# A change to a kernel

A Trainium2 kernel in Tile. Each change is traced through the code before it is run; then its result is given, and at the end why.

## The inputs

From the reference program:

~~~python
kernel_name = 'mk_macaron_d2_jaxref_r8_3ea459'
~~~

The reference program's inputs, by name, type and shape:

~~~text
L0_attn_hidden_states: float32 [4, 512, 256]
L0_attn_Wq: float32 [256, 256]
L0_attn_Wk: float32 [256, 256]
L0_attn_Wv: float32 [256, 256]
L0_attn_Wo: float32 [256, 256]
L0_ffn_wq_gate: int32 [704, 256]
L0_ffn_s_gate: float32 [704]
L0_ffn_wq_up: int32 [704, 256]
L0_ffn_s_up: float32 [704]
L0_ffn_wq_down: int32 [256, 704]
L0_ffn_s_down: float32 [256]
L1_attn_Wq: float32 [256, 256]
L1_attn_Wkv: float32 [256, 128]
L1_attn_Wo: float32 [256, 256]
L1_attn_bo: float32 [256]
L1_ffn_w1: float32 [704, 256]
L1_ffn_w2: float32 [704, 256]
L1_ffn_w3: float32 [256, 704]
~~~

## The kernel

This version passes the check below.

~~~python
import math
from contextlib import ExitStack
import numpy as np
import concourse.bass as bass
import concourse.tile as tile
from concourse import mybir
from concourse.masks import make_identity
from concourse._compat import with_exitstack
F32 = mybir.dt.float32
FR = mybir.dt.float32r
BF = mybir.dt.bfloat16
I32 = mybir.dt.int32
AF = mybir.ActivationFunctionType
ALU = mybir.AluOpType
AX = mybir.AxisListType
PSUM = bass.MemoryType.PSUM
NB = 4
T = 512
NC = 4
D = 256
HID = 704
NMT = 11
EPS_LN = 1e-5
EPS_Q = 1e-8
NEG = -1e30
VS = 17
def merge(main, side):
    out, j = [], 0
    for i, f in enumerate(main):
        out.append(f)
        want = (i + 1) * len(side) // len(main)
        while j < want:
            out.append(side[j])
            j += 1
    out.extend(side[j:])
    return out
@with_exitstack
def macaron(ctx, tc, x, gu0, wd0, s0, sd0, wa0, wq1, wk1, wv1, wo1, bo1, gu1, wd1,
            cs, krow, qrow, out):
    nc = tc.nc
    V, S, G, PE, SY = nc.vector, nc.scalar, nc.gpsimd, nc.tensor, nc.sync
    con = ctx.enter_context(tc.tile_pool(name="con", bufs=1))
    wrk = ctx.enter_context(tc.tile_pool(name="wrk", bufs=2))
    drp = ctx.enter_context(tc.tile_pool(name="drp", bufs=2, space=bass.MemoryType.DRAM))
    pmm = ctx.enter_context(tc.tile_pool(name="pmm", bufs=3, space=PSUM))
    psc = ctx.enter_context(tc.tile_pool(name="psc", bufs=2, space=PSUM))
    pov = ctx.enter_context(tc.tile_pool(name="pov", bufs=1, space=PSUM))
    X = [con.tile([128, NC, D], F32, name=f"X{b}") for b in range(NB)]
    def load_x(b):
        SY.dma_start(X[b], x[b].rearrange("(c p) d -> p c d", p=128))
    load_x(0)
    ident = con.tile([128, 128], F32, name="ident")
    make_identity(nc, ident)
    identb = con.tile([128, 128], BF, name="identb")
    V.tensor_copy(identb, ident)
    mask = con.tile([128, 128], BF, name="mask")
    G.memset(mask, 0.0)
    G.affine_select(mask, mask, pattern=[[-1, 128]], compare_op=ALU.is_ge, fill=NEG,
                    base=0, channel_multiplier=1)
    maskT = con.tile([128, 128], BF, name="maskT")
    G.memset(maskT, 0.0)
    G.affine_select(maskT, maskT, pattern=[[1, 128]], compare_op=ALU.is_ge, fill=NEG,
                    base=0, channel_multiplier=-1)
    ones = con.tile([128, 128], F32, name="ones")
    G.memset(ones, 1.0)
    pw = con.tile([128, NC], F32, name="pw")
    G.memset(pw, -0.5)
    GU = [con.tile([128, 2, NMT * 128], FR, name=f"GU{i}") for i in range(2)]
    WD = [con.tile([128, 6, D], FR, name=f"WD{i}") for i in range(2)]
    s0t = con.tile([128, 12], F32, name="s0t")
    sgh = con.tile([128, 6], F32, name="sgh")
    sgu = con.tile([128, 6], F32, name="sgu")
    sdt = con.tile([128, D], F32, name="sdt")
    def load_ffn0():
        S.dma_start(s0t, s0)
        S.dma_start(sdt, sd0.rearrange("(o d) -> o d", o=1).to_broadcast([128, D]))
        V.tensor_scalar(sgh, s0t[:, 0:6], 0.5, None, ALU.mult)
        V.tensor_tensor(sgu, s0t[:, 0:6], s0t[:, 6:12], ALU.mult)
        G.tensor_scalar(sdt, sdt, 0.25, None, ALU.mult)
        for k in range(2):
            w = wrk.tile([128, NMT * 128], I32, tag="P", name=f"gus{k}", bufs=3)
            (SY if k else S).dma_start(w, gu0[:, k])
            V.tensor_scalar(GU[0][:, k], w, -128.0, None, ALU.add)
        w = wrk.tile([128, 6, D], I32, tag="P", name="wds", bufs=3)
        S.dma_start(w, wd0)
        G.tensor_scalar(WD[0], w, -128.0, None, ALU.add)
    def load_ffn1():
        ws = []
        for k in range(2):
            w = wrk.tile([128, NMT * 128], F32, tag="P", name=f"gu1s{k}", bufs=3)
            SY.dma_start(w, gu1[:, k])
            ws.append(w)
        wd = wrk.tile([128, 6, D], F32, tag="P", name="wd1s", bufs=3)
        SY.dma_start(wd, wd1)
        ab = con.tile([128, 50], F32, name="absum")
        G.memset(ab, 0.0)
        for k in range(2):
            V.tensor_reduce(ab[:, k * 10:k * 10 + 10],
                            ws[k][:, 0:1280].rearrange("p (m c) -> p m c", c=128),
                            AX.X, ALU.add, apply_absolute_value=True)
            V.tensor_reduce(ab[:, 20 + 2 * k:22 + 2 * k],
                            ws[k][:, 1280:1408].rearrange("p (m c) -> p m c", c=64),
                            AX.X, ALU.add, apply_absolute_value=True)
        V.tensor_reduce(ab[:, 24:34], wd[:, 0:5].rearrange("p k (h c) -> p k h c", c=128),
                        AX.X, ALU.add, apply_absolute_value=True)
        V.tensor_reduce(ab[0:64, 34:36], wd[0:64, 5].rearrange("p (h c) -> p h c", c=128),
                        AX.X, ALU.add, apply_absolute_value=True)
        sm = con.tile([128, 4], F32, name="abs3")
        abr = ab[:, 0:24].rearrange("p (m two) -> p two m", two=2)
        V.tensor_reduce(sm[:, 0:2], abr, AX.X, ALU.add)
        V.tensor_reduce(sm[:, 2:3], ab[:, 24:36], AX.X, ALU.add)
        pg = pmm.tile([128, 512], F32, tag="mm", name="pgam")
        PE.matmul(pg[:, 0:3], ones, sm[:, 0:3], start=True, stop=True)
        thr = con.tile([128, 6], F32, name="thr")
        V.tensor_scalar(thr[:, 0:3], pg[:, 0:3], 1.0 / (HID * D), EPS_Q, ALU.mult, ALU.add)
        V.tensor_scalar(thr[:, 3:6], thr[:, 0:3], -0.5, None, ALU.mult)
        V.tensor_scalar(thr[:, 0:3], thr[:, 0:3], 0.5, None, ALU.mult)
        def quant(dst, src, i, nm):
            a = wrk.tile([128, 512], F32, tag="tmp", name=nm, bufs=5)
            shp = src.shape
            n = int(np.prod(shp[1:]))
            av = a[:, :n]
            if len(shp) == 3:
                av = av.rearrange("p (m c) -> p m c", c=shp[2])
            V.tensor_scalar(av, src, thr[:, 3 + i:4 + i], None, ALU.is_lt)
            V.scalar_tensor_tensor(dst, src, thr[:, i:i + 1], av, ALU.is_gt, ALU.subtract)
        for k in range(2):
            for i in range(2):
                for m0, m1 in ((0, 3), (3, 5)):
                    sl = ws[k][:, 0:1280].rearrange("p (m two c) -> p two m c", two=2, c=128)
                    dl = GU[1][:, k, 0:1280].rearrange("p (m two c) -> p two m c", two=2, c=128)
                    quant(dl[:, i, m0:m1], sl[:, i, m0:m1], i, f"qa{k}{i}{m0}")
                c0 = 1280 + 64 * i
                quant(GU[1][:, k, c0:c0 + 64], ws[k][:, c0:c0 + 64], i, f"qb{k}{i}")
        for j in range(3):
            quant(WD[1][:, 2 * j:2 * j + 2], wd[:, 2 * j:2 * j + 2], 2, f"qd{j}")
    def split(dst, src, nm):
        S.copy(dst[0], src)
        V.tensor_tensor(dst[1], src, dst[0].bitcast(F32), ALU.subtract)
    cst = con.tile([128, 2, T], F32, name="cst")
    bot = con.tile([128, D], F32, name="bot")
    WA = {}
    def load_attn0():
        S.dma_start(cst, cs)
        WA[0] = []
        for h in range(4):
            w = wrk.tile([128, 2, D], F32, tag="P", name=f"wa0s{h}", bufs=3)
            S.dma_start(w, wa0[:, h])
            d = con.tile([128, 2, 2, D], FR, tag=f"wa{h}", name=f"wa0{h}", bufs=1)
            split([d[:, i] for i in range(2)], w, f"a0{h}")
            WA[0].append(d)
    def load_attn1():
        SY.dma_start(bot, bo1.rearrange("(o d) -> o d", o=1).to_broadcast([128, D]))
        WA[1] = []
        for h, (src, n) in enumerate(((wq1, D), (wk1, 64), (wv1, 64), (wo1, D))):
            w = wrk.tile([128, 2, n], F32, tag="P", name=f"w1s{h}", bufs=3)
            SY.dma_start(w, src)
            d = con.tile([128, 2, 2, n], FR, tag=f"wa{h}", name=f"wa1{h}", bufs=1)
            split([d[:, i] for i in range(2)], w, f"a1{h}")
            WA[1].append(d)
    Qs = [con.tile([128, 8, T], BF, name=f"Qs{i}") for i in range(2)]
    Ks = [con.tile([128, 8, T], BF, name=f"Ks{i}") for i in range(2)]
    VA = [con.tile([128, NC, 16 * VS + 16], F32, name=f"VA{i}") for i in range(2)]
    for v in VA:
        G.memset(v, 0.0)
        G.memset(v[:, :, 0:16 * VS].rearrange("p c (h e) -> p c h e", e=VS)[:, :, :, 16:17], 1.0)
    def layernorm(b, tag):
        xh = wrk.tile([128, 2, T], FR, tag="xh", name=f"xh{tag}")
        xl = wrk.tile([128, 2, T], FR, tag="xl", name=f"xl{tag}")
        mv = wrk.tile([128, NC, 2], F32, tag="mv", name=f"mv{tag}")
        rs = wrk.tile([128, NC], F32, tag="rs", name=f"rs{tag}")
        xn = [None] * NC
        def stats():
            for c in range(NC):
                bs = wrk.tile([128, 6], F32, tag="bs", name=f"bs{tag}{c}", bufs=4)
                V.bn_stats(bs, X[b][:, c])
                V.bn_aggr(mv[:, c], bs)
            G.tensor_scalar(rs, mv[:, :, 1], EPS_LN, None, ALU.add)
            G.tensor_tensor(rs, rs, pw, ALU.pow)
        def norm():
            for c in range(NC):
                xn[c] = wrk.tile([128, D], F32, tag="xn", name=f"xn{tag}{c}", bufs=4)
                G.tensor_scalar(xn[c], X[b][:, c], mv[:, c, 0:1], rs[:, c:c + 1],
                                ALU.subtract, ALU.mult)
        def tr(k):
            def f():
                p = pmm.tile([128, T], F32, tag="mm", name=f"lt{tag}{k}")
                for c in range(NC):
                    PE.transpose(p[:, c * 128:(c + 1) * 128], xn[c][:, k * 128:(k + 1) * 128], ident)
                S.copy(xh[:, k], p)
                V.tensor_tensor(xl[:, k], p, xh[:, k].bitcast(F32), ALU.subtract)
            return f
        return [stats, norm, tr(0), tr(1)], xh, xl
    def ffn(L, b, tag, last=False):
        th, xh, xl = layernorm(b, tag)
        hh = wrk.tile([128, 5, T], FR, tag="hh", name=f"hh{tag}", bufs=1)
        hl = wrk.tile([128, 5, T], FR, tag="hl", name=f"hl{tag}", bufs=1)
        h5 = wrk.tile([128, T], FR, tag="h5", name=f"h5{tag}", bufs=1)
        def mtile(m):
            p = pmm.tile([128, T], F32, tag="mm", name=f"p{tag}_{m}")
            n = 0
            for xx in (xh, xl):
                for k in range(2):
                    PE.matmul(p, GU[L][:, k, m * 128:(m + 1) * 128], xx[:, k],
                              start=n == 0, stop=n == 3)
                    n += 1
            return p
        def act(i):
            def f():
                if i < 5:
                    pg = mtile(2 * i)
                    pu = mtile(2 * i + 1)
                    r = 128
                    g, u = pg, pu
                else:
                    p = mtile(10)
                    r = 64
                    g, u = p[0:64], p[64:128]
                t = wrk.tile([128, T], F32, tag="tmp", name=f"t{tag}_{i}", bufs=5)[0:r]
                h = wrk.tile([128, T], F32, tag="tmp", name=f"h{tag}_{i}", bufs=5)[0:r]
                if L == 0:
                    a = wrk.tile([128, T], F32, tag="tmp", name=f"a{tag}_{i}", bufs=5)[0:r]
                    S.activation(t, g, AF.Tanh, scale=sgh[0:r, i:i + 1])
                    V.scalar_tensor_tensor(a, t, 1.0, g, ALU.add, ALU.mult)
                    V.scalar_tensor_tensor(h, a, sgu[0:r, i:i + 1], u, ALU.mult, ALU.mult)
                else:
                    S.activation(t, g, AF.Tanh, scale=0.5)
                    V.scalar_tensor_tensor(h, t, 1.0, u, ALU.add, ALU.mult)
                if i < 5:
                    S.copy(hh[:, i], h)
                    G.tensor_tensor(hl[:, i], h, hh[:, i].bitcast(F32), ALU.subtract)
                else:
                    S.copy(h5[0:64], h)
                    V.tensor_tensor(h5[64:128], h, h5[0:64].bitcast(F32), ALU.subtract)
            return f
        def down(c2):
            def f():
                p = pmm.tile([128, 2, D], F32, tag="mm", name=f"d{tag}_{c2}")
                for cc in range(2):
                    c = 2 * c2 + cc
                    ts = slice(c * 128, (c + 1) * 128)
                    lst = [(hh[:, i, ts], i) for i in range(5)] + [(hl[:, i, ts], i) for i in range(5)]
                    lst.append((h5[:, ts], 5))
                    for n, (l, i) in enumerate(lst):
                        PE.matmul(p[:, cc], l, WD[L][:, i], start=n == 0, stop=n == 10)
                xv = X[b][:, 2 * c2:2 * c2 + 2]
                if L == 0:
                    t = wrk.tile([128, 2, D], F32, tag="tmp", name=f"dt{tag}_{c2}", bufs=5)
                    V.tensor_tensor(t, p, sdt.unsqueeze(1).to_broadcast([128, 2, D]), ALU.mult)
                    G.tensor_tensor(xv, xv, t, ALU.add)
                else:
                    V.scalar_tensor_tensor(xv, p, 0.25, xv, ALU.mult, ALU.add)
                if last:
                    SY.dma_start(out[b, 256 * c2:256 * c2 + 256].rearrange("(c p) d -> p c d", p=128), xv)
            return f
        return th + [act(i) for i in (5, 0, 1, 2, 3, 4)] + [down(0), down(1)]
    def attn(L, b, tag):
        th, xh, xl = layernorm(b, tag)
        va = VA[b % 2]
        mr = 96 if L == 0 else 105
        Wq, Wk, Wv, Wo = [[w[:, i] for i in range(2)] for w in WA[L]]
        NV, nvh = (D, 16) if L == 0 else (64, 4)
        def proj(W, m0, M, nm):
            p = pmm.tile([128, T], F32, tag="mm", name=nm)
            n = 0
            for i, xx in ((0, xh), (1, xh), (0, xl)):
                for k in range(2):
                    PE.matmul(p[0:M], W[i][:, k, m0:m0 + M], xx[:, k], start=n == 0, stop=n == 5)
                    n += 1
            return p[0:M]
        def tmp(nm):
            return wrk.tile([128, T], F32, tag="tmp", name=nm + tag, bufs=5)
        def parts(src, dr, nm):
            M = src.shape[0]
            pt = wrk.tile([128, 3, T], BF, tag="tb", name=nm + tag, bufs=3)[0:M]
            r = tmp(nm + "r")[0:M]
            S.copy(pt[:, 0], src)
            V.tensor_tensor(r, src, pt[:, 0], ALU.subtract)
            S.copy(pt[:, 1], r)
            G.tensor_tensor(pt[:, 2], r, pt[:, 1], ALU.subtract)
            SY.dma_start(dr.rearrange("i d h t -> (d h) i t"), pt)
        def fill(dst, dr, nh, which):
            for h0 in range(0, nh, 8):
                n = min(8, nh)
                for blk, i in enumerate({"q": (0, 0, 1, 0, 2, 1), "k": (0, 1, 0, 2, 0, 1)}[which]):
                    SY.dma_start(dst[h0 // 8][blk * 16:blk * 16 + 16, 0:n], dr[i, :, h0:h0 + n])
        def dram(nh, nm):
            return drp.tile([3, 16, nh, T], BF, tag=f"dr{nm}{nh}", name=f"dr{nm}{tag}")
        def rope(W, dst, which):
            def f():
                pa = proj(W, 0, 128, f"pa{which}{tag}")
                pb = proj(W, 128, 128, f"pb{which}{tag}")
                t1, t2, t3, t4 = [tmp(f"r{which}{i}") for i in range(4)]
                cos, sin = cst[:, 0], cst[:, 1]
                V.tensor_tensor(t1, pa, cos, ALU.mult)
                V.tensor_tensor(t4, pa, sin, ALU.mult)
                V.tensor_tensor(t2, pb, sin, ALU.mult)
                V.tensor_tensor(t3, pb, cos, ALU.mult)
                G.tensor_tensor(t1, t1, t2, ALU.subtract)
                G.tensor_tensor(t3, t3, t4, ALU.add)
                dr = dram(16, which)
                parts(t1, dr[:, 0:8], f"ra{which}")
                parts(t3, dr[:, 8:16], f"rc{which}")
                fill(dst, dr, 16, which)
            return f
        def q1():
            dr = dram(16, "q")
            for j in range(2):
                parts(proj(Wq, j * 128, 128, f"pq{j}{tag}"), dr[:, 8 * j:8 * j + 8], f"q{j}")
            fill(Qs, dr, 16, "q")
        def k1():
            dr = dram(4, "k")
            parts(proj(Wk, 0, 64, f"pk{tag}"), dr, "k")
            fill(Ks, dr, 4, "k")
        def kconst():
            for i in range(2):
                if L == 0:
                    G.dma_start(Ks[i][96:98], krow[6:8].unsqueeze(1).to_broadcast([2, 8, T]))
                else:
                    if i == 0:
                        G.dma_start(Ks[0][96:107, 0:4], krow.unsqueeze(1).to_broadcast([11, 4, T]))
                    G.dma_start(Qs[i][96:105], qrow[:, 8 * i:8 * i + 8])
        def vproj(c2):
            def f():
                p = pmm.tile([128, 2, NV], F32, tag="mm", name=f"pv{c2}{tag}")
                for cc in range(2):
                    ts = slice((2 * c2 + cc) * 128, (2 * c2 + cc + 1) * 128)
                    n = 0
                    for i, xx in ((0, xh), (1, xh), (0, xl)):
                        for k in range(2):
                            PE.matmul(p[:, cc], xx[:, k, ts], Wv[i][:, k], start=n == 0, stop=n == 5)
                            n += 1
                dv = va[:, 2 * c2:2 * c2 + 2, 0:nvh * VS].rearrange("p c (h e) -> p c h e", e=VS)
                S.copy(dv[:, :, :, 0:16], p.rearrange("p c (h e) -> p c h e", e=16))
            return f
        def kst(h):
            return (Ks[h // 8], h % 8) if L == 0 else (Ks[0], h % 4)
        def pass1(g):
            half, p0 = g // 2, 4 * (g % 2)
            mx = wrk.tile([128, 4, NC], F32, tag="mx", name=f"mx{g}{tag}")
            def unit(c, hs, N):
                def f():
                    p = psc.tile([128, 2 * T], F32, tag="s", name=f"s1_{g}{c}{hs[0]}{tag}")
                    st = N if len(hs) == 4 else T
                    for i, h in enumerate(hs):
                        kt, ki = kst(4 * g + h)
                        PE.matmul(p[:, i * st:i * st + N], Qs[half][0:mr, p0 + h, c * 128:(c + 1) * 128],
                                  kt[0:mr, ki, 0:N], start=True, stop=False)
                        PE.matmul(p[:, i * st + N - 128:i * st + N], identb, mask, start=False, stop=True)
                    n = len(hs)
                    V.tensor_reduce(mx[:, hs[0]:hs[0] + n, c],
                                    p[:, 0:n * st].rearrange("p (a n) -> p a n", n=st)[:, :, 0:N],
                                    AX.X, ALU.max, negate=True)
                return f
            def fin():
                mh = wrk.tile([128, 2, 4, NC], BF, tag="mh", name=f"mh{g}{tag}")
                V.tensor_copy(mh[:, 0], mx)
                V.tensor_tensor(mh[:, 1], mx, mh[:, 0], ALU.subtract)
                pt = pmm.tile([128, T], BF, tag="mm", name=f"mt{g}{tag}")
                PE.transpose(pt[0:32, 0:128], mh.rearrange("p l h c -> p (l h c)"), identb)
                mt = wrk.tile([32, 128], BF, tag="mt", name=f"mts{g}{tag}")
                V.tensor_copy(mt, pt[0:32, 0:128])
                SY.dma_start(Qs[half][mr:mr + 2, p0:p0 + 4], mt)
            us = [unit(0, (0, 1, 2, 3), 128), unit(1, (0, 1, 2, 3), 256)]
            for c in (2, 3):
                us += [unit(c, (0, 1), 128 * (c + 1)), unit(c, (2, 3), 128 * (c + 1))]
            return us + [fin]
        ctxt = wrk.tile([128, NC, D], F32, tag="ctx", name=f"ctx{tag}", bufs=1)
        def pass2(g):
            half, p0 = g // 2, 4 * (g % 2)
            nr = mr + 2
            o = [None]
            def unit(kc):
                def f():
                    N = T - 128 * kc
                    P = wrk.tile([128, 4 * T], F32, tag="P", name=f"P{g}{kc}{tag}", bufs=3)
                    P = P[:, 0:4 * N].rearrange("p (h n) -> p h n", h=4)
                    st = T if kc < 2 else N
                    for hs in (((0, 1), (2, 3)) if kc < 2 else ((0, 1, 2, 3),)):
                        p = psc.tile([128, 2 * T], F32, tag="s", name=f"s2_{g}{kc}{hs[0]}{tag}")
                        for i, h in enumerate(hs):
                            kt, ki = kst(4 * g + h)
                            PE.matmul(p[:, i * st:i * st + N], kt[0:nr, ki, kc * 128:(kc + 1) * 128],
                                      Qs[half][0:nr, p0 + h, kc * 128:T], start=True, stop=False)
                            PE.matmul(p[:, i * st:i * st + 128], identb, maskT, start=False, stop=True)
                        n = len(hs)
                        S.activation(P[:, hs[0]:hs[0] + n],
                                     p[:, 0:n * st].rearrange("p (a n) -> p a n", n=st)[:, :, 0:N],
                                     AF.Exp, scale=0.25)
                    if kc == 0:
                        o[0] = pov.tile([128, T], F32, tag="o", name=f"o{g}{tag}")
                    for h in range(4):
                        hv = 4 * g + h if L == 0 else h
                        PE.matmul(o[0][32 * h:32 * h + 32, kc * 128:T],
                                  va[:, kc, hv * VS:hv * VS + 32], P[:, h],
                                  start=kc == 0, stop=kc == 3)
                return f
            def fin():
                oT = wrk.tile([128, T], F32, tag="oT", name=f"oT{g}{tag}", bufs=1)
                S.copy(oT, o[0])
                pt = pmm.tile([128, NC, 4, 32], F32, tag="mm", name=f"ot{g}{tag}")
                for c in range(NC):
                    PE.transpose(pt[:, c].rearrange("p i e -> p (i e)"), oT[:, c * 128:(c + 1) * 128], ident)
                ri = wrk.tile([128, NC, 4, 1], F32, tag="ri", name=f"ri{g}{tag}")
                V.reciprocal(ri, pt[:, :, :, 16:17])
                V.tensor_tensor(ctxt[:, :, 64 * g:64 * g + 64].rearrange("p c (i e) -> p c i e", e=16),
                                pt[:, :, :, 0:16], ri.to_broadcast([128, NC, 4, 16]), ALU.mult)
            return [unit(kc) for kc in range(NC)] + [fin]
        ch = wrk.tile([128, 2, T], FR, tag="xh", name=f"ch{tag}")
        cl = wrk.tile([128, 2, T], FR, tag="xl", name=f"cl{tag}")
        def ctr(k):
            def f():
                p = pmm.tile([128, T], F32, tag="mm", name=f"ct{k}{tag}")
                for c in range(NC):
                    PE.transpose(p[:, c * 128:(c + 1) * 128], ctxt[:, c, k * 128:(k + 1) * 128], ident)
                S.copy(ch[:, k], p)
                V.tensor_tensor(cl[:, k], p, ch[:, k].bitcast(F32), ALU.subtract)
            return f
        def oproj(c2):
            def f():
                p = pmm.tile([128, 2, D], F32, tag="mm", name=f"po{c2}{tag}")
                for cc in range(2):
                    ts = slice((2 * c2 + cc) * 128, (2 * c2 + cc + 1) * 128)
                    n = 0
                    for i, xx in ((0, ch), (1, ch), (0, cl)):
                        for k in range(2):
                            PE.matmul(p[:, cc], xx[:, k, ts], Wo[i][:, k], start=n == 0, stop=n == 5)
                            n += 1
                xv = X[b][:, 2 * c2:2 * c2 + 2]
                if L == 1:
                    G.tensor_tensor(xv, xv, bot.unsqueeze(1).to_broadcast([128, 2, D]), ALU.add)
                V.tensor_tensor(xv, xv, p, ALU.add)
            return f
        pre = list(th)
        if b == 0:
            pre.append(kconst)
        if L == 0:
            pre += [rope(Wq, Qs, "q"), rope(Wk, Ks, "k")]
        else:
            pre += [q1, k1]
        pre += [vproj(0), vproj(1)]
        seq = pre + pass1(0)
        for g in range(4):
            seq += merge(pass2(g), pass1(g + 1) if g < 3 else [])
            if g % 2:
                seq.append(ctr(g // 2))
        return seq + [oproj(0), oproj(1)]
    load_ffn0()
    for b in range(1, NB):
        load_x(b)
    def run(lst):
        for f in lst:
            f()
    def F(L, b, s):
        return ffn(L, b, f"f{L}{s}{b}", last=(L == 1 and s == 1))
    def A(L, b):
        return attn(L, b, f"a{L}{b}")
    run(F(0, 0, 0))
    load_attn0()
    load_ffn1()
    slots = [
        (lambda: A(0, 0), lambda: F(0, 1, 0)),
        (lambda: A(0, 1), lambda: F(0, 2, 0) + F(0, 0, 1)),
        (lambda: A(0, 2), lambda: F(0, 3, 0) + F(1, 0, 0) + F(0, 1, 1)),
        (lambda: A(0, 3), lambda: F(1, 1, 0) + F(0, 2, 1)),
        (lambda: A(1, 0), lambda: F(1, 2, 0) + F(0, 3, 1)),
        (lambda: A(1, 1), lambda: F(1, 3, 0) + F(1, 0, 1)),
        (lambda: A(1, 2), lambda: F(1, 1, 1)),
        (lambda: A(1, 3), lambda: F(1, 2, 1)),
    ]
    for i, (a, f) in enumerate(slots):
        if i == 4:
            load_attn1()
        run(merge(a(), f()))
    run(F(1, 3, 1))
def _chunks(w, k):
    return np.ascontiguousarray(w.reshape(k, 128, w.shape[1]).transpose(1, 0, 2))
def _gate_up(wg, wu):
    g, u = wg.T, wu.T
    cols = []
    for i in range(5):
        cols += [g[:, 128 * i:128 * i + 128], u[:, 128 * i:128 * i + 128]]
    cols += [g[:, 640:704], u[:, 640:704]]
    return _chunks(np.concatenate(cols, axis=1), 2)
def _down(wd):
    w = wd.T
    return _chunks(np.concatenate([w, w[640:704]], axis=0), 6)
def _parts(v):
    out = []
    v = v.astype(np.float32).astype(np.float64)
    for _ in range(3):
        m, e = np.frexp(v)
        out.append(np.ldexp(np.rint(m * 256.0) / 256.0, e).astype(np.float32))
        v = v - out[-1]
    return out
def kernel(**inputs):
    import concourse.bacc as _bacc
    from concourse.bass_utils import run_bass_kernel_spmd as _run
    I = {k: np.asarray(v) for k, v in inputs.items()}
    wg, wu, wd = I["L0_ffn_wq_gate"], I["L0_ffn_wq_up"], I["L0_ffn_wq_down"]
    s0 = np.zeros((128, 12), np.float32)
    for i, s in enumerate((I["L0_ffn_s_gate"], I["L0_ffn_s_up"])):
        for m in range(6):
            v = s[128 * m:128 * m + 128]
            s0[:len(v), 6 * i + m] = v
    perm = np.array([h * 16 + e for e in range(16) for h in range(16)])
    kperm = np.array([g * 16 + e for e in range(16) for g in range(4)])
    wa0 = np.stack([
        _chunks(I["L0_attn_Wq"].T[:, perm], 2),
        _chunks(I["L0_attn_Wk"].T[:, perm], 2),
        _chunks(I["L0_attn_Wv"].T, 2),
        _chunks(I["L0_attn_Wo"].T, 2)], axis=1)
    wkv = I["L1_attn_Wkv"]
    wq1, wo1 = _chunks(I["L1_attn_Wq"][:, perm], 2), _chunks(I["L1_attn_Wo"], 2)
    wk1, wv1 = _chunks(wkv[:, kperm], 2), _chunks(wkv[:, 64:], 2)
    half = np.arange(0, 16, 2, dtype=np.float32) / np.float32(16)
    inv = (np.float32(1.0) / np.power(np.float32(10000.0), half)).astype(np.float32)
    fr = np.arange(T, dtype=np.float32)[None, :] * inv[:, None]
    cs = np.stack([np.repeat(np.cos(fr), 16, axis=0), np.repeat(np.sin(fr), 16, axis=0)], axis=1).astype(np.float32)
    start = 2.0 ** (-2.0 ** (-(np.log2(16) - 3.0)))
    slopes = np.array([start ** (i + 1) for i in range(16)], np.float32)
    pos = np.arange(T, dtype=np.float32)
    one = np.ones(T, np.float32)
    hi, lo = (pos >= 256).astype(np.float32), pos % 256
    krow = np.stack([hi, hi, hi, lo, lo, lo, one, one, one, one, one])
    s4 = 4.0 * slopes[:, None].astype(np.float64) * np.ones((1, T))
    qrow = np.stack(_parts(256.0 * s4) + _parts(s4) + _parts(-s4 * pos))
    ins = {
        "x": I["L0_attn_hidden_states"],
        "gu0": _gate_up(wg, wu), "wd0": _down(wd), "s0": s0, "sd0": I["L0_ffn_s_down"],
        "wa0": wa0, "wq1": wq1, "wk1": wk1, "wv1": wv1, "wo1": wo1, "bo1": I["L1_attn_bo"],
        "gu1": _gate_up(I["L1_ffn_w1"], I["L1_ffn_w2"]), "wd1": _down(I["L1_ffn_w3"]),
        "cs": cs, "krow": krow, "qrow": qrow,
    }
    nc = _bacc.Bacc("TRN2", target_bir_lowering=False, num_devices=1)
    arrays, args = {}, []
    for name, a in ins.items():
        a = np.ascontiguousarray(a)
        arrays[f"in_{name}_dram"] = a
        args.append(nc.dram_tensor(f"in_{name}_dram", a.shape, mybir.dt.from_np(a.dtype),
                                   kind="ExternalInput").ap())
    args.append(nc.dram_tensor("out_0_dram", (NB, T, D), F32, kind="ExternalOutput").ap())
    with tile.TileContext(nc) as tc:
        macaron(tc, *args)
    r = _run(nc, [arrays], core_ids=[0])
    return r.results[0]["out_0_dram"]
~~~

## The check

Each version is built for the chip and then run in the instruction-level simulator with its race detector on. The run must end, and the outputs must be finite and agree with the reference within bounds. A version can fail by a data race, a semaphore race, a deadlock, NaN or inf, wrong values, a read of memory that it has not written, or a refusal by the build. The simulator fills memory that was never written with NaN and refuses most reads of bytes that still belong to an earlier tile. Tile gives a tile its slot at its first write; tiles of one tag take their slots in the order in which the code first writes them, while other ready work may be reordered; a deadlock over slots is found when the kernel is built. The race detector takes semaphore waits and drains, with what follows from them, as order. Queue order serves between TensorE's matmuls and transposes, except in the row-tile case below; on another engine it does not order a compute instruction's write after an earlier compute instruction's read, whatever the distance. It also counts as data races, when nothing orders them, two engines on one PSUM bank and 32-partition quadrant, reads included; two matmuls from different row tiles of one tiling mode into one bank and quadrant; and two Pool instructions in which different Q7 cores both read or both write the same 16 partitions, the cores being counted from each operand's start partition. A wait on an engine's compute instruction covers its earlier compute instructions. Most reads of SBUF or PSUM bytes last written under another tensor's name are refused, padding included.

## Change 1, to the kernel above

~~~diff
--- before.py
+++ after.py
@@ -165,12 +165,11 @@
         G.memset(v, 0.0)
         G.memset(v[:, :, 0:16 * VS].rearrange("p c (h e) -> p c h e", e=VS)[:, :, :, 16:17], 1.0)
     def layernorm(b, tag):
-        xh = wrk.tile([128, 2, T], FR, tag="xh", name=f"xh{tag}")
-        xl = wrk.tile([128, 2, T], FR, tag="xl", name=f"xl{tag}")
-        mv = wrk.tile([128, NC, 2], F32, tag="mv", name=f"mv{tag}")
-        rs = wrk.tile([128, NC], F32, tag="rs", name=f"rs{tag}")
+        o = {}
         xn = [None] * NC
         def stats():
+            o["mv"] = mv = wrk.tile([128, NC, 2], F32, tag="mv", name=f"mv{tag}")
+            o["rs"] = rs = wrk.tile([128, NC], F32, tag="rs", name=f"rs{tag}")
             for c in range(NC):
                 bs = wrk.tile([128, 6], F32, tag="bs", name=f"bs{tag}{c}", bufs=4)
                 V.bn_stats(bs, X[b][:, c])
@@ -178,28 +177,31 @@
             G.tensor_scalar(rs, mv[:, :, 1], EPS_LN, None, ALU.add)
             G.tensor_tensor(rs, rs, pw, ALU.pow)
         def norm():
+            mv, rs = o["mv"], o["rs"]
             for c in range(NC):
                 xn[c] = wrk.tile([128, D], F32, tag="xn", name=f"xn{tag}{c}", bufs=4)
-                G.tensor_scalar(xn[c], X[b][:, c], mv[:, c, 0:1], rs[:, c:c + 1],
+                V.tensor_scalar(xn[c], X[b][:, c], mv[:, c, 0:1], rs[:, c:c + 1],
                                 ALU.subtract, ALU.mult)
         def tr(k):
             def f():
+                if k == 0:
+                    o["h"] = wrk.tile([128, 2, T], FR, tag="xh", name=f"xh{tag}")
+                    o["l"] = wrk.tile([128, 2, T], FR, tag="xl", name=f"xl{tag}")
+                xh, xl = o["h"], o["l"]
                 p = pmm.tile([128, T], F32, tag="mm", name=f"lt{tag}{k}")
                 for c in range(NC):
                     PE.transpose(p[:, c * 128:(c + 1) * 128], xn[c][:, k * 128:(k + 1) * 128], ident)
                 S.copy(xh[:, k], p)
                 V.tensor_tensor(xl[:, k], p, xh[:, k].bitcast(F32), ALU.subtract)
             return f
-        return [stats, norm, tr(0), tr(1)], xh, xl
+        return [stats, norm, tr(0), tr(1)], o
     def ffn(L, b, tag, last=False):
-        th, xh, xl = layernorm(b, tag)
-        hh = wrk.tile([128, 5, T], FR, tag="hh", name=f"hh{tag}", bufs=1)
-        hl = wrk.tile([128, 5, T], FR, tag="hl", name=f"hl{tag}", bufs=1)
-        h5 = wrk.tile([128, T], FR, tag="h5", name=f"h5{tag}", bufs=1)
+        th, xo = layernorm(b, tag)
+        ho = {}
         def mtile(m):
             p = pmm.tile([128, T], F32, tag="mm", name=f"p{tag}_{m}")
             n = 0
-            for xx in (xh, xl):
+            for xx in (xo["h"], xo["l"]):
                 for k in range(2):
                     PE.matmul(p, GU[L][:, k, m * 128:(m + 1) * 128], xx[:, k],
                               start=n == 0, stop=n == 3)
@@ -207,6 +209,11 @@
             return p
         def act(i):
             def f():
+                if not ho:
+                    ho["h"] = wrk.tile([128, 5, T], FR, tag="hh", name=f"hh{tag}", bufs=1)
+                    ho["l"] = wrk.tile([128, 5, T], FR, tag="hl", name=f"hl{tag}", bufs=1)
+                    ho["5"] = wrk.tile([128, T], FR, tag="h5", name=f"h5{tag}", bufs=1)
+                hh, hl, h5 = ho["h"], ho["l"], ho["5"]
                 if i < 5:
                     pg = mtile(2 * i)
                     pu = mtile(2 * i + 1)
@@ -235,6 +242,7 @@
             return f
         def down(c2):
             def f():
+                hh, hl, h5 = ho["h"], ho["l"], ho["5"]
                 p = pmm.tile([128, 2, D], F32, tag="mm", name=f"d{tag}_{c2}")
                 for cc in range(2):
                     c = 2 * c2 + cc
@@ -255,7 +263,7 @@
             return f
         return th + [act(i) for i in (5, 0, 1, 2, 3, 4)] + [down(0), down(1)]
     def attn(L, b, tag):
-        th, xh, xl = layernorm(b, tag)
+        th, xo = layernorm(b, tag)
         va = VA[b % 2]
         mr = 96 if L == 0 else 105
         Wq, Wk, Wv, Wo = [[w[:, i] for i in range(2)] for w in WA[L]]
@@ -263,7 +271,7 @@
         def proj(W, m0, M, nm):
             p = pmm.tile([128, T], F32, tag="mm", name=nm)
             n = 0
-            for i, xx in ((0, xh), (1, xh), (0, xl)):
+            for i, xx in ((0, xo["h"]), (1, xo["h"]), (0, xo["l"])):
                 for k in range(2):
                     PE.matmul(p[0:M], W[i][:, k, m0:m0 + M], xx[:, k], start=n == 0, stop=n == 5)
                     n += 1
@@ -279,14 +287,21 @@
             S.copy(pt[:, 1], r)
             G.tensor_tensor(pt[:, 2], r, pt[:, 1], ALU.subtract)
             SY.dma_start(dr.rearrange("i d h t -> (d h) i t"), pt)
-        def fill(dst, dr, nh, which):
-            for h0 in range(0, nh, 8):
-                n = min(8, nh)
-                for blk, i in enumerate({"q": (0, 0, 1, 0, 2, 1), "k": (0, 1, 0, 2, 0, 1)}[which]):
-                    SY.dma_start(dst[h0 // 8][blk * 16:blk * 16 + 16, 0:n], dr[i, :, h0:h0 + n])
+        def fill(dst, dr, half, n, which):
+            for blk, i in enumerate({"q": (0, 0, 1, 0, 2, 1), "k": (0, 1, 0, 2, 0, 1)}[which]):
+                SY.dma_start(dst[half][blk * 16:blk * 16 + 16, 0:n], dr[i, :, 8 * half:8 * half + n])
         def dram(nh, nm):
             return drp.tile([3, 16, nh, T], BF, tag=f"dr{nm}{nh}", name=f"dr{nm}{tag}")
-        def rope(W, dst, which):
+        drs = {}
+        def fills(half):
+            def f():
+                fill(Qs, drs["q"], half, 8, "q")
+                if L == 0:
+                    fill(Ks, drs["k"], half, 8, "k")
+                elif half == 0:
+                    fill(Ks, drs["k"], 0, 4, "k")
+            return f
+        def rope(W, which):
             def f():
                 pa = proj(W, 0, 128, f"pa{which}{tag}")
                 pb = proj(W, 128, 128, f"pb{which}{tag}")
@@ -301,17 +316,17 @@
                 dr = dram(16, which)
                 parts(t1, dr[:, 0:8], f"ra{which}")
                 parts(t3, dr[:, 8:16], f"rc{which}")
-                fill(dst, dr, 16, which)
+                drs[which] = dr
             return f
         def q1():
             dr = dram(16, "q")
             for j in range(2):
                 parts(proj(Wq, j * 128, 128, f"pq{j}{tag}"), dr[:, 8 * j:8 * j + 8], f"q{j}")
-            fill(Qs, dr, 16, "q")
+            drs["q"] = dr
         def k1():
             dr = dram(4, "k")
             parts(proj(Wk, 0, 64, f"pk{tag}"), dr, "k")
-            fill(Ks, dr, 4, "k")
+            drs["k"] = dr
         def kconst():
             for i in range(2):
                 if L == 0:
@@ -326,7 +341,7 @@
                 for cc in range(2):
                     ts = slice((2 * c2 + cc) * 128, (2 * c2 + cc + 1) * 128)
                     n = 0
-                    for i, xx in ((0, xh), (1, xh), (0, xl)):
+                    for i, xx in ((0, xo["h"]), (1, xo["h"]), (0, xo["l"])):
                         for k in range(2):
                             PE.matmul(p[:, cc], xx[:, k, ts], Wv[i][:, k], start=n == 0, stop=n == 5)
                             n += 1
@@ -337,9 +352,12 @@
             return (Ks[h // 8], h % 8) if L == 0 else (Ks[0], h % 4)
         def pass1(g):
             half, p0 = g // 2, 4 * (g % 2)
-            mx = wrk.tile([128, 4, NC], F32, tag="mx", name=f"mx{g}{tag}")
+            mo = {}
             def unit(c, hs, N):
                 def f():
+                    if c == 0:
+                        mo[0] = wrk.tile([128, 4, NC], F32, tag="mx", name=f"mx{g}{tag}")
+                    mx = mo[0]
                     p = psc.tile([128, 2 * T], F32, tag="s", name=f"s1_{g}{c}{hs[0]}{tag}")
                     st = N if len(hs) == 4 else T
                     for i, h in enumerate(hs):
@@ -353,6 +371,7 @@
                                     AX.X, ALU.max, negate=True)
                 return f
             def fin():
+                mx = mo[0]
                 mh = wrk.tile([128, 2, 4, NC], BF, tag="mh", name=f"mh{g}{tag}")
                 V.tensor_copy(mh[:, 0], mx)
                 V.tensor_tensor(mh[:, 1], mx, mh[:, 0], ALU.subtract)
@@ -365,7 +384,7 @@
             for c in (2, 3):
                 us += [unit(c, (0, 1), 128 * (c + 1)), unit(c, (2, 3), 128 * (c + 1))]
             return us + [fin]
-        ctxt = wrk.tile([128, NC, D], F32, tag="ctx", name=f"ctx{tag}", bufs=1)
+        co = {}
         def pass2(g):
             half, p0 = g // 2, 4 * (g % 2)
             nr = mr + 2
@@ -396,6 +415,9 @@
                                   start=kc == 0, stop=kc == 3)
                 return f
             def fin():
+                if g == 0:
+                    co["c"] = wrk.tile([128, NC, D], F32, tag="ctx", name=f"ctx{tag}", bufs=1)
+                ctxt = co["c"]
                 oT = wrk.tile([128, T], F32, tag="oT", name=f"oT{g}{tag}", bufs=1)
                 S.copy(oT, o[0])
                 pt = pmm.tile([128, NC, 4, 32], F32, tag="mm", name=f"ot{g}{tag}")
@@ -406,10 +428,12 @@
                 V.tensor_tensor(ctxt[:, :, 64 * g:64 * g + 64].rearrange("p c (i e) -> p c i e", e=16),
                                 pt[:, :, :, 0:16], ri.to_broadcast([128, NC, 4, 16]), ALU.mult)
             return [unit(kc) for kc in range(NC)] + [fin]
-        ch = wrk.tile([128, 2, T], FR, tag="xh", name=f"ch{tag}")
-        cl = wrk.tile([128, 2, T], FR, tag="xl", name=f"cl{tag}")
         def ctr(k):
             def f():
+                if k == 0:
+                    co["h"] = wrk.tile([128, 2, T], FR, tag="xh", name=f"ch{tag}")
+                    co["l"] = wrk.tile([128, 2, T], FR, tag="xl", name=f"cl{tag}")
+                ctxt, ch, cl = co["c"], co["h"], co["l"]
                 p = pmm.tile([128, T], F32, tag="mm", name=f"ct{k}{tag}")
                 for c in range(NC):
                     PE.transpose(p[:, c * 128:(c + 1) * 128], ctxt[:, c, k * 128:(k + 1) * 128], ident)
@@ -422,7 +446,7 @@
                 for cc in range(2):
                     ts = slice((2 * c2 + cc) * 128, (2 * c2 + cc + 1) * 128)
                     n = 0
-                    for i, xx in ((0, ch), (1, ch), (0, cl)):
+                    for i, xx in ((0, co["h"]), (1, co["h"]), (0, co["l"])):
                         for k in range(2):
                             PE.matmul(p[:, cc], xx[:, k, ts], Wo[i][:, k], start=n == 0, stop=n == 5)
                             n += 1
@@ -432,19 +456,13 @@
                 V.tensor_tensor(xv, xv, p, ALU.add)
             return f
         pre = list(th)
-        if b == 0:
-            pre.append(kconst)
         if L == 0:
-            pre += [rope(Wq, Qs, "q"), rope(Wk, Ks, "k")]
+            pre += [rope(Wq, "q"), rope(Wk, "k")]
         else:
             pre += [q1, k1]
         pre += [vproj(0), vproj(1)]
-        seq = pre + pass1(0)
-        for g in range(4):
-            seq += merge(pass2(g), pass1(g + 1) if g < 3 else [])
-            if g % 2:
-                seq.append(ctr(g // 2))
-        return seq + [oproj(0), oproj(1)]
+        return dict(pre=pre, const=kconst, fills=fills, pass1=pass1, pass2=pass2,
+                    post=[[], [ctr(0)], [], [ctr(1), oproj(0), oproj(1)]])
     load_ffn0()
     for b in range(1, NB):
         load_x(b)
@@ -457,21 +475,47 @@
         return attn(L, b, f"a{L}{b}")
     run(F(0, 0, 0))
     load_attn0()
+    order = [(0, b) for b in range(NB)] + [(1, b) for b in range(NB)]
+    side = [
+        lambda: F(0, 2, 0),
+        lambda: F(0, 3, 0) + F(0, 0, 1),
+        lambda: F(1, 0, 0) + F(0, 1, 1),
+        lambda: F(1, 1, 0) + F(0, 2, 1),
+        lambda: F(1, 2, 0) + F(0, 3, 1),
+        lambda: F(1, 3, 0) + F(1, 0, 1),
+        lambda: F(1, 1, 1),
+        lambda: F(1, 2, 1),
+    ]
+    cur = A(0, 0)
+    run(merge(cur["pre"], F(0, 1, 0)))
+    cur["const"]()
+    cur["fills"](0)()
+    cur["fills"](1)()
     load_ffn1()
-    slots = [
-        (lambda: A(0, 0), lambda: F(0, 1, 0)),
-        (lambda: A(0, 1), lambda: F(0, 2, 0) + F(0, 0, 1)),
-        (lambda: A(0, 2), lambda: F(0, 3, 0) + F(1, 0, 0) + F(0, 1, 1)),
-        (lambda: A(0, 3), lambda: F(1, 1, 0) + F(0, 2, 1)),
-        (lambda: A(1, 0), lambda: F(1, 2, 0) + F(0, 3, 1)),
-        (lambda: A(1, 1), lambda: F(1, 3, 0) + F(1, 0, 1)),
-        (lambda: A(1, 2), lambda: F(1, 1, 1)),
-        (lambda: A(1, 3), lambda: F(1, 2, 1)),
-    ]
-    for i, (a, f) in enumerate(slots):
-        if i == 4:
+    run(cur["pass1"](0))
+    for n in range(8):
+        L, b = order[n]
+        nxt = None
+        if n == 3:
             load_attn1()
-        run(merge(a(), f()))
+        if n < 7:
+            nxt = A(*order[n + 1])
+        main, pre = [], []
+        for g in range(4):
+            p1 = cur["pass1"](g + 1) if g < 3 else (nxt["pass1"](0) if nxt else [])
+            seq = merge(cur["pass2"](g), p1) + cur["post"][g]
+            if g < 2 and nxt:
+                h = len(nxt["pre"]) // 2
+                seq = merge(seq, nxt["pre"][:h] if g == 0 else nxt["pre"][h:])
+            if g == 1 and nxt:
+                if n == 3:
+                    seq.append(nxt["const"])
+                seq.append(nxt["fills"](0))
+            if g == 3 and nxt:
+                seq.append(nxt["fills"](1))
+            main += seq
+        run(merge(main, side[n]()))
+        cur = nxt
     run(F(1, 3, 1))
 def _chunks(w, k):
     return np.ascontiguousarray(w.reshape(k, 128, w.shape[1]).transpose(1, 0, 2))
~~~

### Trace

1. The diff, in order.
 - `layernorm`: tiles `mv`, `rs`, `xh`, `xl` are created inside the steps and passed through dict `o`; the normalisation moves from `G` to `V`.
 - `ffn`: `hh`, `hl`, `h5` (bufs=1) are created in the first `act`.
 - `fill` takes a half; new `fills(half)`, with `drs` keeping the DRAM tiles (tags `drq16`, `drk16`, `drk4`, bufs=2).
 - `mx`, `ctxt`, `ch`, `cl` are created late.
 - `attn` returns a dict; `kconst` is no longer in `pre`.
 - Driver: the next attention's `pre` runs in groups 0 and 1 of the current one, `fills(0)` after group 1, `fills(1)` after group 3, `nxt["const"]` at n=3 after group 1, and `load_attn1()` at the start of n=3.

2. Layernorm. `V.tensor_scalar(xn[c], X[b][:, c], mv[:, c, 0:1], rs[:, c:c + 1], ...)` has SBUF operands and two fp32 [P,1] scalars, which the Trainium skill's VectorE page allows since they share a dtype. `stats` writes `mv` and `rs` before `norm` reads them. `ffn` runs `act(5)` first, which fills `ho` before any `down`. Names have writers before readers.

3. Are the inputs of the early `pre` ready? n=0 takes X[1] after F(0,1,0), in the prologue. n=3 takes X[0] after F(1,0,0), in `side[2]`. n=6 takes X[3] after F(1,3,0), in `side[5]`. Each side list is fully emitted one trip earlier, so each layernorm sees the right residual.

4. Do slots of `xh`/`xl` (bufs=2) form a cycle? `pre` has 8 entries, h=4. Group 0 emits stats, norm, tr(0), tr(1); group 1 emits q, k, v0, v1. The merge over 13 entries puts vproj(1) after ctr(0). So `xh` of the next attention is live when `ch` is written; the second slot comes from an ffn tile whose matmuls need neither `ch` nor `ctxt`. After vproj(1) one slot is free while `ch` lives until oproj. No tile waits on something that waits on it. `hh`, `mx`, `ctxt` and the DRAM tags likewise have their last reads emitted before the tile that must replace them.

5. `load_attn1` at n=3. `d = con.tile(..., tag=f"wa{h}", bufs=1)`: wa13's first write needs wa03 released, and wa03 is read by `oproj` of A(0,3), emitted later in this trip. wa00, wa01, wa02 were last read by A(0,3)'s `pre` in n=2, so those free at once. Does wa13 block its own release? Its staging tile `w1s3` holds one of three `P` slots while its split waits. pass2 of A(0,3) needs `P` tiles one unit at a time, and two slots remain, taken from the free pool. `oproj` of A(0,3) uses nothing from wa13, and A(1,0)'s `pre` uses wa10, wa11, wa12 only. Other ready S and V work may pass the waiting split. The printed lines give a delay rather than a cycle, though this is the place where a build deadlock would be most plausible.

6. Early fills in layer 0, n=0. After group 1, `fills(0)` writes Qs[0] and Ks[0] rows 0:96. What remains of A(0,0) that uses Qs or Ks is pass2(2), pass1(3), pass2(3): `half = g // 2` = 1, and `kst(h)` gives Ks[1] for heads 8 to 15. Group 3 also emits nxt pass1(0), which reads Qs[0] and Ks[0], already filled. `fills(1)` comes after pass2(3). Layer 0 is consistent.

7. Early fills in layer 1, n=4: current A(1,0), next A(1,1). `kst` returns `(Ks[0], h % 4)` for every h when L is 1. After group 1, `fills(0)` runs `fill(Ks, drs["k"], 0, 4, "k")`, whose DMA is `SY.dma_start(dst[half][blk * 16:blk * 16 + 16, 0:n], ...)` with dst[0] = Ks[0], rows 0:96, slots 0:4. Who still reads them for batch 0? pass2(2) and pass2(3), through `kt[0:nr, ki, ...]`, and pass1(3), through `kt[0:mr, ki, 0:N]`, with kt = Ks[0]. These are traced after the write, so dependency tracking makes them wait for it and see batch 1's keys. Queries and `va` are still batch 0's (VA[0]). Heads 8 to 15 of batch 0 in layer 1 therefore weight batch 0's values by scores on batch 1's keys. The same happens at n=5 and n=6; at n=7 there is no next attention. This is ordered, hence not a race, and it is wrong on every schedule.

8. `kconst` at n=3, after group 1 of A(0,3). It writes `Qs[i][96:105]` for i=0 and 1, all 8 heads. Rows 96:98 of Qs[1], heads 0:4, hold A(0,3)'s negated maxima from pass1(2).fin, and pass2(2) then reads qrow values there. In layer 0 Ks rows 96:98 are ones, so this is a per-query constant: head 8 has slope 2^-4.5, 1024 × 0.0442 = 45, times 0.25 = 11, which cancels in the softmax.
 The next write is worse: pass1(3).fin in group 2 runs `SY.dma_start(Qs[half][mr:mr + 2, p0:p0 + 4], mt)` with mr=96, half=1, p0=4, over qrow rows 96 and 97 of heads 12 to 15. `const` is called once for layer 1, so those ALiBi rows stay damaged for all four batches. They multiply `hi`, which is 1 for keys at 256 and above: a second certain value error.

9. NaN or inf instead? Step 7 gives pass2(2) a maximum from the old keys with scores on new ones: exp(0.25·difference). Overflow needs a raw difference above about 350, and a zero denominator a similar one the other way. Queries and keys come from layernormed rows, so finite results are far likelier. VA's leftover columns in layer 1 (hv·17+32 reaches 83, beyond 68) are finite layer 0 data whose products land in unread output rows.

10. Weighing. Build and ordering look sound on the printed lines; step 5 leaves a small chance of a slot deadlock. Certain on every schedule are the overwritten Ks[0] in layer 1 for three batches and the overwritten ALiBi rows. The forecast is a run that ends with finite but wrong outputs.

Verdict before the run: it gives wrong values (chance of passing: 3 in 100).

### Result

The version deadlocked.

~~~text
DeadlockException: Deadlock detected!
Tile xnf0010_394 (needed by I-395, InstTensorScalarPtr from kernel.py::183) is waiting for a slot of tag 'xn' of pool 'wrk' (bufs=4); all of that tag's slots are held by xna000_386, xna001_388, xna002_390, xna003_392.
If the tiles on a line above must be live at the same time, raise bufs= for their tag or give some of them another tag.
  line 587, in kernel: with tile.TileContext(nc) as tc:
~~~

## Trying a fix

xnf0010 is F(0,1,0)'s first normalised tile; xna000 to xna003 fill tag xn (bufs=4). The change's merge(cur["pre"], F(0,1,0)) emits both norm steps, then F's tr(0), then A's. F's tr(0) takes the earlier mm tile but needs xnf001; these need the xna00 slots, released only by A's transposes, whose mm tiles come later in tag order. One step can hold norm and both transposes; four more 1 KiB slots would leave SBUF, near 207 KiB by count, too full. The same slip: ctr(0) opens ch before vproj(1) ends nxt's xh, with an ffn xh possibly live; post moves behind the merge. Steps 7 and 8 found two hidden value faults: layer 1 therefore alternates Ks by batch, and its constants are written per half, the second after pass2(3).

~~~diff
--- before.py
+++ after.py
@@ -195,5 +195,5 @@
                 V.tensor_tensor(xl[:, k], p, xh[:, k].bitcast(F32), ALU.subtract)
             return f
-        return [stats, norm, tr(0), tr(1)], o
+        return [stats, lambda: (norm(), tr(0)(), tr(1)())], o
     def ffn(L, b, tag, last=False):
         th, xo = layernorm(b, tag)
@@ -300,5 +300,5 @@
                     fill(Ks, drs["k"], half, 8, "k")
                 elif half == 0:
-                    fill(Ks, drs["k"], 0, 4, "k")
+                    fill(Ks[b % 2:], drs["k"], 0, 4, "k")
             return f
         def rope(W, which):
@@ -328,12 +328,10 @@
             parts(proj(Wk, 0, 64, f"pk{tag}"), dr, "k")
             drs["k"] = dr
-        def kconst():
-            for i in range(2):
-                if L == 0:
-                    G.dma_start(Ks[i][96:98], krow[6:8].unsqueeze(1).to_broadcast([2, 8, T]))
-                else:
-                    if i == 0:
-                        G.dma_start(Ks[0][96:107, 0:4], krow.unsqueeze(1).to_broadcast([11, 4, T]))
-                    G.dma_start(Qs[i][96:105], qrow[:, 8 * i:8 * i + 8])
+        def kconst(i):
+            if L == 0:
+                G.dma_start(Ks[i][96:98], krow[6:8].unsqueeze(1).to_broadcast([2, 8, T]))
+            else:
+                G.dma_start(Ks[i][96:107, 0:4], krow.unsqueeze(1).to_broadcast([11, 4, T]))
+                G.dma_start(Qs[i][96:105], qrow[:, 8 * i:8 * i + 8])
         def vproj(c2):
             def f():
@@ -350,5 +348,5 @@
             return f
         def kst(h):
-            return (Ks[h // 8], h % 8) if L == 0 else (Ks[0], h % 4)
+            return (Ks[h // 8], h % 8) if L == 0 else (Ks[b % 2], h % 4)
         def pass1(g):
             half, p0 = g // 2, 4 * (g % 2)
@@ -489,5 +487,6 @@
     cur = A(0, 0)
     run(merge(cur["pre"], F(0, 1, 0)))
-    cur["const"]()
+    cur["const"](0)
+    cur["const"](1)
     cur["fills"](0)()
     cur["fills"](1)()
@@ -504,13 +503,16 @@
         for g in range(4):
             p1 = cur["pass1"](g + 1) if g < 3 else (nxt["pass1"](0) if nxt else [])
-            seq = merge(cur["pass2"](g), p1) + cur["post"][g]
+            seq = merge(cur["pass2"](g), p1)
             if g < 2 and nxt:
                 h = len(nxt["pre"]) // 2
                 seq = merge(seq, nxt["pre"][:h] if g == 0 else nxt["pre"][h:])
+            seq += cur["post"][g]
             if g == 1 and nxt:
                 if n == 3:
-                    seq.append(nxt["const"])
+                    seq.append(lambda: nxt["const"](0))
                 seq.append(nxt["fills"](0))
             if g == 3 and nxt:
+                if n == 3:
+                    seq.append(lambda: nxt["const"](1))
                 seq.append(nxt["fills"](1))
             main += seq
~~~

In code order xn now never exceeds four live tiles and xh two, so those tags cannot form a cycle. Layer 1 keeps current and next keys in different Ks tiles, and no constant lands on rows still in use. SBUF grows by nothing. The main risk left is wa13, whose slot waits for oproj of A(0,3) while w1s3 holds one P slot of three; two remain, which should suffice. Passing is likely. Chance of passing: 80 in 100.

The patched version passed the check.

The pass confirms that the patched version builds, runs in order and gives right values in the simulator; it was not run on a chip. It cures the slot cycle. It gives up steps placed between a layernorm's `norm` and its transposes. Changing the prologue's merge is another place to mend. The moved `post`, the alternating `Ks` and the split `kconst` were not tested alone, so no run shows the need for each. The code shows it for the last two. For `ctr(0)` it shows a slot that can be freed later in the code than the write that needs it, but the message names no `xh` tile, and a closed cycle there is not shown.

## Why change 1 failed

The deciding rule is the check's: tiles of one tag are first written in the order in which the code writes them. Slots are therefore safe when, in every tag, what frees a slot stands earlier in the code than the write that needs it. The passing kernel had the same four slots, but its A(0,0) list has 61 entries against 12, so the ffn's `norm` followed A's eleventh entry, past both transposes.

On a chip. The build stops while the instructions are being ordered, so no program exists and nothing reaches a chip.

The trace in hindsight. Step 4 went wrong. It asked about `xh`/`xl`, named `hh`, `mx`, `ctxt` and the DRAM tags as "likewise" safe, and never counted `xn`. Step 2 checked only the operands of `xn[c]`. No step expanded the prologue merge, although the diff replaces a 61-entry main list by one of 8. Step 10's "Build and ordering look sound" rested on that gap, and step 5 placed the most plausible deadlock at `load_attn1`, which the message does not name and which the patched version keeps.

Steps 7 and 8 describe value faults that the code supports. They lay behind a build that never finished, and the patched version mends them along with the deadlock, so no run shows them by themselves.

To carry over. When a change alters list lengths or the order in which step lists are merged, write out the merged order and count the live tiles of every shared tag, including those whose tile() line did not change. Then check whether the step that frees a slot stands behind one that needs it through another tag.
